# A change to a kernel

A Trainium2 kernel in raw Bass. Each change is traced through the code before it is run; then its result is given, and at the end why.

## The inputs

From the reference program:

~~~python
kernel_name = 'mk_adaln_ffn_d2_seqx_r8_7a10b1'
~~~

The reference program's inputs, by name, type and shape:

~~~text
x: float32 [128, 32, 128]
cond_8: float32 [128, 8]
L0_cond_W_base: float32 [128, 128]
L0_cond_b_base: float32 [128]
L0_cond_As: float32 [8, 16, 128]
L0_cond_Bs: float32 [8, 128, 16]
L0_ffn_weight: float32 [128, 128]
L0_ffn_gamma: float32 [128]
L0_ffn_beta: float32 [128]
L1_cond_skill_gate: float32 [8, 128, 512]
L1_cond_skill_up: float32 [8, 128, 512]
L1_cond_skill_down: float32 [8, 512, 128]
L1_cond_shared_gate: float32 [128, 512]
L1_cond_shared_up: float32 [128, 512]
L1_cond_shared_down: float32 [512, 128]
L1_ffn_w_gate: float32 [384, 128]
L1_ffn_w_up: float32 [384, 128]
L1_ffn_w_down: float32 [128, 384]
~~~

## The kernel

This version passes the check below. Parts that the changes do not touch are left out, as marked.

~~~python
from contextlib import ExitStack
import concourse.bass as bass
from concourse import mybir
F32 = mybir.dt.float32
F32R = mybir.dt.float32r
BF16 = mybir.dt.bfloat16
I32 = mybir.dt.int32
I16 = mybir.dt.int16
U16 = mybir.dt.uint16
U32 = mybir.dt.uint32
ALU = mybir.AluOpType
ACT = mybir.ActivationFunctionType
X = mybir.AxisListType.X
ADD, SUB, MUL = ALU.add, ALU.subtract, ALU.mult
T = 32
E = 8
SL = 8
NT = 39
NSLOT = SL * NT
XR = 4
RM = 12582912.0
J0 = 2
EARLY = J0 + 3
class Queue:
    def __init__(self, sem):
        self.sem, self.n, self.items = sem, 0, []
    def do(self, fn, *waits, sig=True):
        self.n += bool(sig)
        self.items.append((waits, fn, self.sem if sig else None, 1))
        return (self.sem, self.n)
    def dma(self, fn, sem, count, *waits):
        self.items.append((waits, fn, sem, 16))
        return (sem, 16 * count)
    def wait(self, *waits):
        self.items.append((waits, None, None, 0))
    def emit(self, eng):
        seen = {}
        for waits, fn, sem, by in self.items:
            for s, v in waits:
                if v > seen.get(s.name, 0):
                    eng.wait_ge(s, v)
                    seen[s.name] = v
            if fn is not None:
                ins = fn(eng)
                if sem is not None:
                    ins.then_inc(sem, by)
def program(nc, x, cond, Wb, bb, As, Bs, fw, gamma, beta, sg, su, sd, hg, hu, hd, wg, wu, wd, out):
    ctx = ExitStack()
    with ctx:
        base = 16512
        off = [base]
        def at(name, shape, dt, o=None):
            n = 2 if dt in (BF16, I16, U16) else 4
            for d in shape[1:]:
                n *= d
            n = (n + 31) // 32 * 32
            if o is None:
                o = off[0]
                off[0] += n
            assert o + n <= 229344, (name, o + n)
            return nc.alloc_sbuf_tensor_at(name, shape, dt, offset=o)
        def sem(name):
            return ctx.enter_context(nc.semaphore(name))
        ps = ctx.enter_context(nc.psum_tensor("ps", [128, 4096], F32))
# ... lines 65 to 67 left out
        WQ = at("WQ", [128, 9, 128], F32)
        S = at("S", [128, 192], F32)
        S4 = at("S4", [128, 48], F32)
        etI = at("etI", [1, 2, 40], I32)
        ordI = at("ordI", [1, NSLOT], I32)
        sidx = at("sidx", [128, 8], U32)
        R1 = off[0]
        WD = at("WD", [128, 2, E * 512], F32R)
        Wr = at("Wr", [128, 3, 2, 2, 512], F32R)
        RX = off[0]
        XT = at("XT", [128, 2, T, 128], F32R)
        C = at("C", [128, T, 128], F32)
        RH = off[0]
        Gb = at("Gb", [128, 2, 512], F32)
        HbS = at("HbS", [128, 4, 512], F32)
        Hh = at("Hh", [128, 4, 512], F32R)
        Hl = at("Hl", [128, 4, 512], F32R)
        RQ = off[0]
        xg = at("xg", [128, XR, 2, SL * T], F32R)
        Yb = at("Yb", [128, 4, 2, 128], F32)
        off[0] = RQ + 24576
        tern = at("tern", [128, 128], BF16)
        SHh = [at(f"SHh{m}", [128, 512], F32R) for m in range(2)]
        SHl = [at(f"SHl{m}", [128, 512], F32R) for m in range(2)]
        SD = at("SD", [128, 2, 512], F32R)
# ... lines 93 to 119 left out
        etF = at("etF", [1, 40], F32)
        ST = at("ST", [128, 2, 8], F32)
        KC = at("KC", [128, 8], F32)
# ... lines 123 to 129 left out
        BT = at("BT", [128, 128], F32)
# ... lines 131 to 141 left out
        U = at("U", [128, 3, 4096], F32, R1 + 49152)
        G = at("G", [128, 3, 4096], F32, RH)
        tS = at("tS", [128, 4, 1024], F32, R1)
        U_i = at("U_i", [128, 3, 4096], I16, R1)
        UA = at("UA", [128, 12, 1024], I16, R1 + 16384)
# ... lines 147 to 151 left out
        wscr = nc.dram_tensor("wscr", (E * 128, 2048), F32, kind="Internal").ap()
        yscr = nc.dram_tensor("yscr", (SL * NT, 4096), F32, kind="Internal").ap()
        pe, act, dve, pool, sp = (Queue(sem(n)) for n in ("s_pe", "s_act", "s_dve", "s_pool", "s_sp"))
        def tr(o_, i_, id_):
            return lambda e: e.transpose(o_, i_, id_)
        def mm(o_, l, r, start, stop):
            return lambda e: e.matmul(o_, l, r, start=start, stop=stop, skip_group_check=True)
        def cp(o_, i_):
            return lambda e: e.tensor_copy(o_, i_)
        def acp(o_, i_, func=ACT.Copy, **kw):
            return lambda e: e.activation(o_, i_, func, **kw)
        def tt(o_, a, b, op):
            return lambda e: e.tensor_tensor(o_, a, b, op)
        def ts(o_, a, s1, s2, op0, op1=ALU.bypass):
            return lambda e: e.tensor_scalar(o_, a, s1, s2, op0, op1)
        def stt(o_, a, s, b, op0, op1):
            return lambda e: e.scalar_tensor_tensor(out=o_, in0=a, scalar=s, in1=b, op0=op0, op1=op1)
        def red(o_, i_, op, absv=False):
            return lambda e: e.tensor_reduce(o_, i_, X, op, apply_absolute_value=absv)
        def split(src, hi, lo, *waits, free=()):
            a = act.do(acp(hi, src), *waits, *free)
            return a, dve.do(tt(lo, src, hi.bitcast(F32), SUB), a, *waits, *free)
        s_in = [sem(f"s_in{i}") for i in range(8)]
        s_wst = [sem(f"s_wst{i}") for i in range(4)]
# ... lines 176 to 178 left out
        NG = 2 * E
        NR = NG + 3
        def load_w(n):
# ... lines 182 to 192 left out
            else:
                l_stg[n] = sp.dma(lambda e: e.dma_start(dst, src), s_wd[n - NR], 1)
        def opt(d, k):
            return (d[k],) if k in d else ()
        d_rm = dve.do(lambda e: e.memset(S4[:, 36:37], RM))
        d_one = dve.do(lambda e: e.memset(S4[0:1, 40:41], 1.0))
        RMC = S4[:, 36:37]
# ... lines 200 to 204 left out
        for a_, b_ in ((0, 4), (4, 8), (8, 16), (16, 24), (24, 32)):
# ... lines 206 to 218 left out
        k_bc = pool.do(lambda e: e.iota(bcI[:, :], pattern=[[0, 1]], base=0, channel_multiplier=1))
        k0 = pool.do(lambda e: e.memset(tri[:, :], 1.0))
        k_id = pool.do(lambda e: e.affine_select(out=identF[:, :], in_=identF[:, :], compare_op=ALU.not_equal, fill=1.0,
                                                 base=0, pattern=[[-1, 128]], channel_multiplier=1), k0)
        k_tri = pool.do(lambda e: e.affine_select(out=tri[:, :], in_=tri[:, :], compare_op=ALU.is_gt, fill=0.0,
                                                  base=0, pattern=[[1, 128]], channel_multiplier=-1), k0)
        k_ctr = pool.do(ts(ctr[:, :], identF[:, :], 1.0, -1.0 / 128, MUL, ADD), k_id)
        k_kc = pool.do(lambda e: e.memset(KC[:, 0:4], -0.5))
        k_kd = pool.do(lambda e: e.memset(KC[:, 4:5], 1.0 / 128))
        nw, nd = 0, NR
        w_out = {}
        def split_w(count):
            nonlocal nw, nd
            for n in range(nw, min(nw + count, NR)):
                b = n % 8
                if n < NG:
                    hi, lo, free = wst[:, n % 4, 0, :], wst[:, n % 4, 1, :], opt(w_out, n - 4)
                else:
                    m = n - NG
                    hi, lo, free = (SHh[m][:, :], SHl[m][:, :], ()) if m < 2 else (SD[:, 0, :], SD[:, 1, :], ())
                a = act.do(acp(hi, stg[:, b, :]), l_stg[n], *free)
                stg_free[n] = pool.do(tt(lo, stg[:, b, :], hi.bitcast(F32), SUB), a)
                if n < NG:
                    w_out[n] = sp.dma(lambda e, n=n: e.dma_start(
                        wscr[128 * (n // 2):128 * (n // 2) + 128, 1024 * (n % 2):1024 * (n % 2) + 1024],
                        wst[:, n % 4, :, :].bitcast(F32).rearrange("p a h -> p (a h)")), s_wst[n % 4], n // 4 + 1, stg_free[n])
# ... lines 245 to 250 left out
        def split_d(e_):
            ws = slice(512 * e_, 512 * e_ + 512)
            hi, lo = WD[:, 0, ws], WD[:, 1, ws]
            a = act.do(acp(hi, wdr[:, e_, :]), l_stg[NR + e_])
            return pool.do(tt(lo, wdr[:, e_, :], hi.bitcast(F32), SUB), a)
        tok = {}
        def route():
# ... lines 258 to 261 left out
            p_ = pe.do(tr(bank[6][:, 384:512], w2r[:, :], identF[:, :]), a, k_id)
            tok["w2"] = dve.do(cp(w2T[:, :], bank[6][:, 384:512]), p_)
            d_ = dve.do(lambda e: e.reciprocal(S[:, 14:15], S[:, 13:14]), c_e)
            d_ = dve.do(ts(S[:, 16:24], S[:, 16:24], S[:, 14:15], None, MUL), d_)
            a = dve.do(cp(iof[:, :], ioi[:, :]), k_io8)
            d_ = dve.do(lambda e: e.max(S[:, 24:32], S[:, 16:24]), d_)
            yield
            d_i = dve.do(lambda e: e.max_index(sidx[:, :], S[:, 24:32], S[:, 16:24]), d_)
            d_ = dve.do(tt(S[:, 32:33], S[:, 24:25], S[:, 25:26], ADD), d_)
            dve.do(cp(S[:, 40:42], sidx[:, 0:2]), d_i)
            d_ = dve.do(lambda e: e.reciprocal(S[:, 33:34], S[:, 32:33]), d_)
            d2 = (dve.sem, dve.n - 1)
            dve.do(ts(S[:, 48:56], iof[:, 0:8], S[:, 40:41], None, ALU.is_equal), d2)
            d_ = dve.do(ts(S[:, 34:36], S[:, 24:26], S[:, 33:34], None, MUL), d_)
# ... lines 276 to 279 left out
            yield True
            pe.do(mm(bank[6][:, 0:8], tri[:, :], S[:, 64:72], True, True), d4, k_tri, sig=False)
            p_ = pe.do(mm(bank[6][:, 8:16], ones[:, :], S[:, 64:72], True, True))
            yield True
            dve.do(cp(S[:, 72:80], bank[6][:, 0:8]), p_)
            d_ = dve.do(ts(S[:, 80:88], bank[6][:, 8:16], 1.0 / SL, 0.5 - 0.5 / SL, MUL, ADD), p_)
            yield
            d_f = dve.do(red(S[:, 10:11], fwr[:, :], ADD, True), l_fw)
            d_ = dve.do(ts(S[:, 80:88], S[:, 80:88], RM, RM, ADD, SUB), d_)
            yield
            d_ = dve.do(cp(S[:, 88:96], S[:, 80:88]), d_)
            yield
            for i in range(1, E):
                d_ = dve.do(tt(S[:, 88 + i:89 + i], S[:, 87 + i:88 + i], S[:, 88 + i:89 + i], ADD), d_)
                yield
            d_ = dve.do(tt(S[:, 96:104], S[:, 88:96], S[:, 80:88], SUB), d_)
            d5 = dve.do(ts(etF[:, 0:NT], iof[0:1, 0:NT], S[0:1, 88:89], None, ALU.is_ge))
            yield
            d_ = dve.do(stt(S[:, 96:104], S[:, 96:104], float(SL), S[:, 72:80], MUL, ADD), d_)
            yield True
            p_f = pe.do(mm(bank[6][:, 16:17], ones[:, :], S[:, 10:11], True, True), d_f)
            for i in range(1, E - 1):
                yield
                d5 = dve.do(stt(etF[:, 0:NT], iof[0:1, 0:NT], S[0:1, 88 + i:89 + i], etF[:, 0:NT], ALU.is_ge, ADD), d5)
                if i < 3:
                    k = 48 if i == 1 else 56
                    d_ = dve.do(tt(S[:, k:k + 8], S[:, k:k + 8], S[:, 96:104], MUL), d_)
                if i == 3:
                    d_ = dve.do(red(S[:, 42:44].rearrange("p (k a) -> p k a", a=1),
                                    S[:, 48:64].rearrange("p (k e) -> p k e", k=2), ADD), d_)
                if i == 4:
                    for p in range(4):
                        tok["sidx"] = dve.do(ts(sidx[:, 2 * p:2 * p + 2], S[:, 42:44], 4.0, float(p), MUL, ADD), d_)
            yield
            dve.do(ts(tmpP[:, :], iof[:, :], S[:, 42:43], None, ALU.is_equal), d_)
            dve.do(ts(etI[:, 0, 0:NT], etF[:, 0:NT], 512.0, None, MUL), d5)
            tok["et"] = dve.do(ts(etI[:, 1, 0:NT], etF[:, 0:NT], 128.0, None, MUL), d5)
            yield True
            dve.do(cp(bcF[:, :], bcI[:, :]), k_bc)
            d_P = dve.do(stt(Pm[:, :], iof[:, :], S[:, 43:44], tmpP[:, :], ALU.is_equal, ADD), (dve.sem, dve.n - 1))
            yield
            d_ = dve.do(ts(S[:, 44:45], bank[6][:, 16:17], 0.7 / 16384, None, MUL), p_f)
            yield
            d6 = dve.do(ts(S[:, 45:46], S[:, 44:45], -1.0, None, MUL), d_)
            dve.do(ts(tpos[:, :], fwr[:, :], S[:, 44:45], None, ALU.is_gt), d_)
            yield
            d_ = dve.do(ts(tneg[:, :], fwr[:, :], S[:, 45:46], None, ALU.is_lt), d6)
            yield True
            p_ = pe.do(mm(bank[6][0:1, 0:NSLOT], bcF[:, :], Pm[:, :], True, True), d_P)
            d7 = dve.do(tt(tsc[:, :], tpos[:, :], tneg[:, :], ADD), d_)
            d_ = dve.do(tt(tpos[:, :], tpos[:, :], tneg[:, :], SUB), d_)
            yield
            d7 = dve.do(red(S[:, 46:47], tsc[:, :], ADD), d7)
# ... lines 333 to 336 left out
            yield True
            tok["ord"] = dve.do(cp(ordI[:, :], bank[6][0:1, 0:NSLOT]), p_)
            yield True
            pe.do(mm(bank[6][:, 18:20], ones[:, :], S[:, 46:48], True, True), d_, tok["ord"], sig=False)
            p_ = pe.do(tr(bank[6][:, 384:512], tpos[:, :], identF[:, :]), tok["w2"])
            yield True
            d_ = dve.do(ts(S[:, 140:141], bank[6][:, 18:19], 1.0, None, ALU.max), p_)
            tok["tern"] = dve.do(cp(tern[:, :], bank[6][:, 384:512]), p_)
            yield
            d_ = dve.do(lambda e: e.reciprocal(S[:, 141:142], S[:, 140:141]), d_)
# ... lines 347 to 350 left out
        def fill(k=1):
            nonlocal held
            for _ in range(k):
                if not held:
                    held = bool(next(routing, True))
# ... lines 356 to 360 left out
        def cols(j):
            return slice(512 * j, 512 * j + 512)
        def hidden(i):
            if 0 <= i < 8:
                b = i % 3
                pe.do(mm(A1, AsTh[:, :], xTh[:, b, :], True, False), a_xh[i], d_ws[1], *opt(d_hs, i - 1), sig=False)
                pe.do(mm(A1, AsTl[:, :], xTh[:, b, :], False, False), sig=False)
                p_h[i] = pe.do(mm(A1, AsTh[:, :], xTl[:, b, :], False, True), d_xl[i])
                d_hs[i] = dve.do(tt(hs[:, i % 2, :].rearrange("p (t b) -> p t b", t=4), A1.rearrange("p (t b) -> p t b", t=4),
                                    w2T[:, :].rearrange("p (a b) -> p a b", a=1).broadcast_to([128, 4, 128]), MUL),
                                 p_h[i], tok["w2"], *opt(p_z, i - 2))
        def rows():
            for k in range(3):
                p_ = pe.do(mm(AZ[:, k:k + 1], grow[0:1, k, :], S4[0:1, 40:41], True, True), l_gb, d_one, sig=(k == 2))
            d_ = dve.do(cp(S[:, 8:10], AZ[:, 0:2]), p_)
            d_bb = dve.do(cp(S[:, 143:144], AZ[:, 2:3]), p_)
            p_ = pe.do(mm(AV[:, 0:128], bsr[:, :], ctr[:, :], True, True), l_bs)
            tok["bt"] = act.do(acp(BT[:, :], AV[:, 0:128]), p_)
            p_ = pe.do(mm(AZ[:, 8:9], ctr[:, :], S[:, 143:144], True, True), d_bb)
            tok["bc"] = act.do(acp(KC[:, 5:6], AZ[:, 8:9]), p_)
            tok["gb"] = dve.do(tt(KC[:, 6:7], KC[:, 5:6], S[:, 8:9], MUL), tok["bc"])
        def norm_in(i):
            if 0 <= i < 8:
                b = i % 3
                pe.do(mm(AZ, WbTh[:, :], xTh[:, b, :], True, False), a_ws[0], tok["bc"], *opt(a_zg, i - 1), sig=False)
                pe.do(mm(AZ, WbTl[:, :], xTh[:, b, :], False, False), d_ws[0], sig=False)
                pe.do(mm(AZ, WbTh[:, :], xTl[:, b, :], False, False), sig=False)
                p_z[i] = pe.do(mm(AZ, BT[:, :], hs[:, i % 2, :], False, True), tok["bt"], d_hs[i])
                a_sq[i] = act.do(acp(sq[:, i % 2, :], AZ, ACT.Square, bias=KC[:, 5:6]), p_z[i], *opt(p_v, i - 2))
                a_zg[i] = act.do(acp(xnT[:, cols(i)], AZ, ACT.Identity, scale=S[:, 8:9], bias=KC[:, 6:7]), p_z[i], tok["gb"])
        SPLITS = (0, 2, 2, 3, 3, 2, 2, 2, 0, 3, 0, 0)
        for n in range(12):
# ... lines 393 to 430 left out
            if 0 <= i < 8:
                B = AR[i % 2]
# ... lines 433 to 446 left out
        a_wm = (act.sem, act.n)
        d_w01, d_sidx, d_ord, d_et = tok["w01"], tok["sidx"], tok["ord"], tok["et"]
        d_ = dve.do(red(S[:, 180:181], S[:, 184:192], ALU.max), *d_red.values())
        def turn_max(src, B, d_):
            return pe.do(tr(B[0:1, 0:128], src, identF[:, :]), d_)
        def top_max(B, k, p_):
            return dve.do(red(S4[0:1, 41 + k:42 + k], B[0:1, 0:128], ALU.max), p_)
        def spread_max(B, k, d_):
            return pe.do(mm(B[:, 128:129], S4[0:1, 40:41].broadcast_to([1, 128]), S4[0:1, 41 + k:42 + k], True, True), d_, d_one)
        def keep_warm(k, B, w_, x_, *waits):
            for _ in range(k):
                pe.do(mm(B, w_, x_, True, True), *waits, sig=False)
        def allmax(src, B, k, d_, *busy):
            def warm(i):
                if busy:
                    keep_warm(busy[0][i], *busy[1:])
            warm(0)
            p_ = turn_max(src, B, d_)
            warm(1)
            p_ = spread_max(B, k, top_max(B, k, p_))
            warm(2)
            return p_
        k_ = allmax(S[:, 180:181], bank[6], 0, d_, (12, 1, 7), bank[2], WbTh[:, :], xTh[:, 0, :])
        d_ = dve.do(ts(S[:, 182:183], bank[6][:, 128:129], 1e-8, 1.0 / 127, ALU.max, MUL), k_)
        dve.do(lambda e: e.reciprocal(S[:, 183:184], S[:, 182:183]), d_)
        d_sa = dve.do(tt(S[:, 180:181], S[:, 182:183], S[:, 142:143], MUL), d_)
        a_q, p_q, d_q, d_qt = {}, {}, {}, {}
        lastA = (pe.sem, pe.n), (act.sem, act.n)
        fP = {}
        def quant(j):
            c = slice(512 * j, 512 * j + 512)
            a_q[j] = act.do(acp(xnT[:, c], xnT[:, c], ACT.Identity, scale=S[:, 183:184], bias=RMC), d_sa, d_rm)
            d_qt[j] = dve.do(ts(qT[:, c], xnT[:, c], RM, None, SUB), a_q[j], *lastA)
        def product(j):
            c = slice(512 * j, 512 * j + 512)
            for t in range(4):
                p_ = pe.do(mm(bank[5 + j % 3][:, 128 * t:128 * t + 128], qT[:, c][:, 128 * t:128 * t + 128], tern[:, :],
                              True, True), d_qt[j], *opt(fP, j - 3), sig=(t == 3))
            p_q[j] = p_
        def add_x(j):
            xj = X1w[:, 512 * j:512 * j + 512]
            d_q[j] = dve.do(stt(xj, bank[5 + j % 3], S[:, 180:181], xj, MUL, ADD), p_q[j])
        d_xt = []
        def turn_x(j):
            B = bank[5 + j % 3]
            for t in range(4):
                p_ = pe.do(tr(B[:, 128 * t:128 * t + 128], X1[:, 4 * j + t, :], identF[:, :]),
                           d_q[j], sig=(t == 3))
            hi, lo = (XT[:, a, 4 * j:4 * j + 4, :].rearrange("p t b -> p (t b)") for a in range(2))
            a = act.do(acp(hi, B), p_, *lastA, k_wm, d_ord)
            d_ = dve.do(tt(lo, B, hi.bitcast(F32), SUB), a)
            fP[j] = d_
            d_xt.append(d_)
        BG, BU, BY, BX = (bank[0], bank[1]), (bank[2], bank[3]), (bank[4], bank[5]), (bank[6], bank[7])
        fG, fU, fY, fX = [lastA, lastA], [lastA, lastA], [lastA, lastA], [(), ()]
        HK = 4 * J0
        d_hb, p_up, a_up, p_dn, h_lo, d_y, k_g, d_k = {}, {}, {}, {}, {}, {}, {}, {}
        d_c, a_k = [], {}
        free1 = (*lastA, k_wm, d_ord, *w_out.values())
        def place(n):
            return (n if n < HK else n + 2) % 4
        def shared_up(n, *free):
            j, q, b = n // 4, n % 4, n % 2
            xh, xl = (XT[:, a, 4 * j:4 * j + 4, :].rearrange("p t b -> p (t b)") for a in range(2))
            ws = slice(128 * q, 128 * q + 128)
            for m, B in ((0, BG[b]), (1, BU[b])):
                pe.do(mm(B, SHh[m][:, ws], xh, True, False), d_xt[j], k_wm, a_wm, *(fG[b], fU[b])[m], sig=False)
                pe.do(mm(B, SHl[m][:, ws], xh, False, False), sig=False)
                p_up[n] = pe.do(mm(B, SHh[m][:, ws], xl, False, True))
                if m == 0:
                    a_up[n] = act.do(acp(Gb[:, b, :], B, ACT.Gelu_apprx_tanh), p_up[n], *opt(d_hb, n - 2), *free)
                    fG[b] = (a_up[n],)
        def shared_hidden(n, *free):
            d_hb[n] = dve.do(tt(HbS[:, place(n), :], Gb[:, n % 2, :], BU[n % 2], MUL), p_up[n], a_up[n], *opt(h_lo, n - 4), *free)
            fU[n % 2] = (d_hb[n],)
        def shared_split(n, eng, *free):
            a = act.do(acp(Hh[:, place(n), :], HbS[:, place(n), :]), d_hb[n], *opt(p_dn, n - 4), *free)
            h_lo[n] = eng.do(tt(Hl[:, place(n), :], HbS[:, place(n), :], Hh[:, place(n), :].bitcast(F32), SUB), a)
        def flat(A, j, a=0, b=4):
            return A[:, 4 * j + a:4 * j + b, :].rearrange("p t c -> p (t c)")
        def shared_down(m):
            j, q = m // 4, m % 4
            k = 0 if j < J0 else j % 2
            B, ws = BY[k], slice(128 * q, 128 * q + 128)
            hi, lo = Hh[:, place(m), :], Hl[:, place(m), :]
            pe.do(mm(B, SD[:, 0, ws], hi, q == 0, False), h_lo[m], *fY[k], sig=False)
            pe.do(mm(B, SD[:, 1, ws], hi, False, False), sig=False)
            p_ = p_dn[m] = pe.do(mm(B, SD[:, 0, ws], lo, False, q == 3))
            if q == 3:
                if j < EARLY:
                    d_y[j] = act.do(acp(flat(C, j), B), p_, *(free1 if j < J0 else ()))
                else:
                    d_y[j] = dve.do(tt(flat(C, j), B, flat(C, j), ADD), p_, a_k[j])
                fY[k] = (d_y[j],)
        reg, regw = {}, {}
        def expert_of(i):
            def ld(e):
                reg[i] = e.value_load(etI[0:1, 0, i:i + 1], min_val=0, max_val=7 * 512)
            pe.items.append(((d_et,), ld, None, 0))
        s_wr = [sem(f"s_wr{k}") for k in range(3)]
        l_wr, p_unit = {}, {}
        def load_tile(i):
            def ld(e):
                regw[i] = e.value_load(etI[0:1, 1, i:i + 1], min_val=0, max_val=7 * 128)
            sp.items.append(((d_et,), ld, None, 0))
            l_wr[i] = sp.dma(lambda e: e.dma_start(
                Wr[:, i % 3, :, :, :].bitcast(F32).rearrange("p m a h -> p (m a h)"), wscr[bass.ds(regw[i], 128), :]),
                s_wr[i % 3], i // 3 + 1, *(w_out.values() if i == 2 else ()), *((k_wd,) if i == 0 else ()), *opt(p_unit, i - 3))
        expert_of(0)
        def shared_first(n):
            if n < HK:
                shared_up(n, *free1)
                shared_hidden(n, *free1)
            if 1 <= n <= HK:
                shared_split(n - 1, pool if n - 1 < 4 else dve, *free1)
            if 2 <= n < HK + 2:
                shared_down(n - 2)
        for j in range(11):
            if j < 8:
                quant(j)
            if 1 <= j < 9:
                product(j - 1)
            if 2 <= j < 10:
                add_x(j - 2)
            if 3 <= j:
                turn_x(j - 3)
            if 3 <= j:
                k_wd = split_d(j - 3)
            if 4 <= j:
                shared_first(j - 4)
        for n in range(7, HK + 2):
            shared_first(n)
        part1 = [a_q[7], p_q[7], d_xt[7]]
        for i in (2, 0, 1):
            load_tile(i)
        def four_bits():
            Sb = S4[:, 0:36]
            w9 = WQ[:, :, :].rearrange("p k (q i) -> p (k q) i", i=32)
            def wide(c):
                return c.rearrange("p (q a) -> p q a", a=1).broadcast_to([128, 36, 32])
            d_ = dve.do(lambda e: e.tensor_reduce(Sb, w9, X, ALU.max, apply_absolute_value=True), l_r9)
            yield
            d_ = dve.do(ts(Sb, Sb, 1.0 / 7.0, 1e-12, MUL, ALU.max), d_)
            yield
            d_ = dve.do(lambda e: e.reciprocal(S[:, 104:140], Sb), d_)
            yield
            d_ = dve.do(tt(w9, w9, wide(S[:, 104:140]), MUL), d_)
            yield
            d_ = dve.do(ts(WQ[:, :, :], WQ[:, :, :], RM, RM, ADD, SUB), d_)
            yield
            tok["wq"] = dve.do(tt(w9, w9, wide(Sb), MUL), d_)
        bits = four_bits()
        last_of = {n % 4: n for n in range(HK)}
        fH = [tuple(p_dn[last_of[2 * b + u]] for u in range(2)) for b in range(2)]
        fHb = [(h_lo[last_of[u]],) for u in range(2)]
        fGb = [(d_hb[HK - 2 + u],) for u in range(2)]
        fYb = [(), (), (), ()]
        fY[1] = (d_xt[7],)
        fX = [(d_xt[7],), (d_xt[7],)]
        first = tuple(part1)
        regb, k_xg = {}, {}
        def fetch(i):
            def ld(e):
                regb[i] = nc.values_load_multi_w_load_instructions(
                    ordI[0:1, SL * i:SL * i + SL], engines=(mybir.EngineType.Pool,), min_val=0, max_val=127)[1]
            pool.items.append(((d_ord,), ld, None, 0))
            for s in range(SL):
                k_xg[i] = pool.do(lambda e, s=s: e.tensor_copy(
                    xg[:, i % XR, :, T * s:T * s + T], XT[:, :, :, bass.ds(regb[i][s], 1)].rearrange("p a t o -> p a (t o)")),
                    *first, *opt(p_unit, i - XR), sig=(s == SL - 1))
        d_h, h_split = {}, {}
        def unit(i, u):
            xh, xl = (xg[:, i % XR, a, :] for a in range(2))
            pe.wait(k_xg[i], l_wr[i], k_wd, *fG[u], *fU[u])
            for m, B in ((0, BG[u]), (1, BU[u])):
                for q in range(2):
                    cs = slice(256 * u + 128 * q, 256 * u + 128 * q + 128)
                    o_ = B[:, 256 * q:256 * q + 256]
                    wh, wl = (Wr[:, i % 3, m, a, cs] for a in range(2))
                    pe.do(mm(o_, wh, xh, True, False), sig=False)
                    pe.do(mm(o_, wl, xh, False, False), sig=False)
                    p_ = pe.do(mm(o_, wh, xl, False, True), sig=(q == 1))
                if m == 0:
                    a = act.do(acp(Gb[:, u, :], B, ACT.Gelu_apprx_tanh), p_, *(opt(d_h, (i - 1, u)) or fGb[u]))
                    fG[u] = (a,)
            d_h[i, u] = dve.do(tt(HbS[:, u, :], Gb[:, u, :], BU[u], MUL), p_, a, *(opt(h_split, (i - 1, u)) or fHb[u]))
            fU[u] = (d_h[i, u],)
            p_unit[i] = p_
        def split_h(i):
            b = i % 2
            for u in range(2):
                hi, lo = (A[:, 2 * b + u, :] for A in (Hh, Hl))
                a = act.do(acp(hi, HbS[:, u, :]), d_h[i, u], *fH[b])
                h_split[i, u] = dve.do(tt(lo, HbS[:, u, :], hi.bitcast(F32), SUB), a)
        s_y = [sem(f"s_y{k}") for k in range(4)]
        y_tok = [None] * 4
        def half(q, h):
            return slice(256 * (q % 2) + 128 * h, 256 * (q % 2) + 128 * h + 128)
        def down(i):
            b, r = i % 2, i % 4
            for h in range(2):
                Z = BY[b][:, 256 * h:256 * h + 256]
                out_ = Z.rearrange("p (a n) -> p a n", a=2)
                for q in range(4):
                    pe.do(lambda e, q=q, h=h, out_=out_: e.matmul(out_, Hh[:, 2 * b + q // 2, half(q, h)], WD[:, :, bass.ds(reg[i] + 128 * q, 128)],
                                                                    start=(q == 0), stop=False, skip_group_check=True),
                          h_split[i, q // 2], *fY[b], sig=False)
                    p_ = pe.do(lambda e, q=q, h=h, Z=Z: e.matmul(Z[:, 0:128], Hl[:, 2 * b + q // 2, half(q, h)], WD[:, 0, bass.ds(reg[i] + 128 * q, 128)],
                                                                   start=False, stop=(q == 3), skip_group_check=True),
                               sig=(q == 3 and h == 1))
            fH[b] = (p_,)
            return p_
        def sum_y(i, p_):
            b, r = i % 2, i % 4
            for h in range(2):
                d_ = dve.do(red(Yb[:, r, h, :].rearrange("p (n a) -> p n a", a=1),
                                BY[b][:, 256 * h:256 * h + 256].rearrange("p (a n) -> p n a", a=2), ADD), p_, *fYb[r])
            y_tok[r] = sp.dma(lambda e, i=i, r=r: e.dma_start(
                yscr[SL * i:SL * i + SL, :].rearrange("(r s) (t h) -> (s t) r h", r=2, t=T), Yb[:, r, :, :]), s_y[r], i // 4 + 1, d_)
            fYb[r] = (y_tok[r],)
            fY[b] = (d_,)
        p_down = {}
        for i in range(XR):
            fetch(i)
        for i in range(NT + 1):
            if i >= 2:
                sum_y(i - 2, p_down[i - 2])
            if i < NT:
                if i:
                    expert_of(i)
                unit(i, 0)
                unit(i, 1)
                split_h(i)
                if i + 3 < NT:
                    load_tile(i + 3)
                if i + XR < NT:
                    fetch(i + XR)
            else:
                for n in range(HK, HK + 2):
                    shared_up(n, d_h[NT - 1, n % 2])
                    shared_hidden(n)
                shared_split(HK, dve, p_down[NT - 2])
            if i >= 4:
                next(bits, None)
            if i >= 1:
                p_down[i - 1] = down(i - 1)
        sum_y(NT - 1, p_down[NT - 1])
        moe_done = ((pe.sem, pe.n), (dve.sem, dve.n), (act.sem, act.n))
        l_g = {}
        pool.wait(*y_tok, d_sidx, *moe_done)
        for p in (2, 3, 0, 1):
            s_g = sem(f"s_g{p}")
            for k, D in enumerate((G0, G1)):
                l_g[p] = pool.dma(lambda e, k=k, D=D, p=p: e.indirect_dma_start(
                    out=D[:, 8 * p:8 * p + 8, :].rearrange("p t c -> p (t c)"), out_offset=None,
                    in_=yscr.rearrange("n (q c) -> (n q) c", q=4),
                    in_offset=bass.IndirectOffsetOnAxis(ap=sidx[:, 2 * p + k:2 * p + k + 1], axis=0)), s_g, k + 1)
        def weigh(j):
            k_g[j] = act.do(acp(flat(G0, j), flat(G0, j), ACT.Identity, scale=S[:, 38:39]), l_g[j // 2], d_w01)
            d_k[j] = dve.do(stt(flat(G0, j), flat(G1, j), S[:, 39:40], flat(G0, j), MUL, ADD), k_g[j])
        def turn_k(j):
            nonlocal fK
            for t in range(4):
                p_ = pe.do(tr(BX[1][:, 128 * t:128 * t + 128], G0[:, 4 * j + t, :], identF[:, :]), d_k[j], *fK, sig=(t == 3))
            if j < EARLY:
                d_y[j] = dve.do(tt(flat(C, j), BX[1], flat(C, j), ADD), p_, d_y[j])
                fK = (d_y[j],)
            else:
                a_k[j] = act.do(acp(flat(C, j), BX[1]), p_)
                fK = (a_k[j],)
        def largest_c(j):
            d_c.append(dve.do(red(S[:, 184 + j:185 + j], flat(C, j), ALU.max, True), d_y[j]))
        fK = fX[1]
        def turn_wf(g_):
            nonlocal d_wf
            for q in range(3):
                p_ = pe.do(tr(BX[0][:, 128 * q:128 * q + 128], WQ[:, 3 * g_ + q, :], identF[:, :]), *fX[0], *opt(a_wf, g_ - 1),
                           *((d_wf,) if d_wf else ()), tok["wq"], sig=(q == 2))
            src = BX[0][:, 0:384]
            if g_ == 2:
                a_wf[g_] = act.do(acp(WFd[:, :, :].rearrange("p k c -> p (k c)"), src), p_)
                return
            h_ = WFh[:, 3 * g_:3 * g_ + 3, :].rearrange("p k c -> p (k c)")
            l_ = WFl[:, 3 * g_:3 * g_ + 3, :].rearrange("p k c -> p (k c)")
            a_wf[g_], d_wf = split(src, h_, l_, p_)
        a_wf, d_wf = {}, None
        weighs = {16: 5, 18: 6, 20: 7, 22: 0, 24: 1, 25: 2, 27: 3, 28: 4}
        turns = {n + 2: j for n, j in weighs.items()}
        largest = {25: (0,), 26: (5,), 27: (1,), 28: (2,), 30: (3,), 32: (6, 4)}
        for n in range(HK, 34):
            if HK + 2 <= n < 32:
                shared_up(n)
                shared_hidden(n, *moe_done)
            if HK + 1 < n <= 32:
                shared_split(n - 1, dve if n < 17 or n > 30 else pool, *(moe_done if n - 1 >= HK + 2 else (p_down[NT - 2],)))
            if n >= HK + 2:
                shared_down(n - 2)
            if n in turns:
                turn_k(turns[n])
            if n in (11, 12, 13):
                turn_wf(n - 11)
            if n in weighs:
                weigh(weighs[n])
            if n in largest:
                for j in largest[n]:
                    largest_c(j)
        largest_c(7)
        end2 = [(pe.sem, pe.n), (act.sem, act.n), (dve.sem, dve.n), (pool.sem, pool.n)]
        act.do(acp(S[:, 11:12], S[:, 13:14], ACT.Sigmoid))
        SX, IX, SU, IU, SG_, IG, SGQ, S2, I2, S3, I3, SXQ, SGR, TMP, MXC, MXG, MXU, MX2, MX3, RC = range(44, 64)
        GM, UM, G2M, OM = 66, 78, 90, 104
        def col(k):
            return S[:, k:k + 1]
        def slot(s):
            return ps[:, 1024 * s:1024 * s + 1024]
        def sloti(s):
            return slot(s).bitcast(I32)
        Uf = U[:, :, :].rearrange("p k n -> p (k n)")
        Gf = G[:, :, :].rearrange("p k n -> p (k n)")
        def pc(p):
            return slice(1024 * p, 1024 * p + 1024)
        d_ = dve.do(red(col(TMP), S[:, 184:192], ALU.max), *d_c)
        k_ = allmax(col(TMP), bank[7], 1, d_, (7, 1, 8), bank[0], SHh[0][:, 0:128], XT[:, 0, 0:4, :].rearrange("p t b -> p (t b)"))
        d_ = dve.do(ts(col(SX), bank[7][:, 128:129], 1.0 / 32767, 1e-12, MUL, ALU.max), k_)
        d_ix = dve.do(lambda e: e.reciprocal(col(IX), col(SX)), d_)
        d_sxq = dve.do(ts(col(SXQ), col(SX), 1.0 / 32767, None, MUL), d_)
        xch, xcl = {}, {}
        def quant_c(j):
            cs = slice(512 * j, 512 * j + 512)
            hi = XCh[:, cs].bitcast(F32)
            if j % 2:
                c_ = pool.do(ts(C_i[:, cs], flat(C, j), col(IX), 0.0, MUL, ADD), d_ix, *end2)
            else:
                c_ = act.do(acp(C_i[:, cs], flat(C, j), ACT.Identity, scale=col(IX)), d_ix, *end2)
            if j == 0:
                xch[j] = act.do(acp(XCh[:, cs], C_i[:, cs]), c_)
            else:
                xch[j] = pool.do(ts(XCh[:, cs], C_i[:, cs], 1.0, 0.0, MUL, ADD), c_, *end2)
            if j in (3, 5, 7):
                k_ = pool.do(ts(flat(C, j), C_i[:, cs], 1.0, 0.0, MUL, ADD), c_)
                xcl[j] = pool.do(tt(XCl[:, cs], flat(C, j), hi, SUB), xch[j], k_)
            else:
                xcl[j] = dve.do(tt(XCl[:, cs], C_i[:, cs], hi, SUB), xch[j], *end2)
        fs = {s: (*end2, d_sxq) for s in range(4)}
        g_red, u_red = {}, {}
        def piece(q, jp):
            return 4 * q + jp
        def products(w_, q, jp, s):
            wh, wl = WFh[:, 3 * w_ + q, :], WFl[:, 3 * w_ + q, :]
            for h in range(2):
                j, B = 2 * jp + h, bank[2 * s + h]
                cs = slice(512 * j, 512 * j + 512)
                pe.do(mm(B, wh, XCh[:, cs], True, False), xch[j], d_wf, *fs[s], sig=False)
                pe.do(mm(B, wl, XCh[:, cs], False, False), sig=False)
                p_ = pe.do(mm(B, wh, XCl[:, cs], False, True), xcl[j])
            return p_
        def unit(q, jp, s):
            p_, p = products(1, q, jp, s), piece(q, jp)
            a = act.do(acp(Gf[:, pc(p)], slot(s)), p_, *end2)
            fs[s] = (a,)
            return p, a
        def largest_of(D, p, m, tok_):
            return dve.do(red(S[:, m + p:m + p + 1], D[:, pc(p)], ALU.max, True), tok_)
        def scale_of(sc, iv, mx, p_):
            d_ = dve.do(ts(col(sc), mx, col(SXQ), 1e-12, MUL, ALU.max), p_, d_sxq)
            d_ = dve.do(lambda e: e.reciprocal(col(iv), col(sc)), d_)
            return dve.do(tt(col(iv), col(iv), col(SX), MUL), d_)
# ... lines 814 to 824 left out
        HALF = {"a": slice(0, 512), "b": slice(512, 1024)}
# ... lines 826 to 829 left out
        slots, of = [2, 3], {}
        def up_unit(k):
            p_u[k] = products(0, *order[k], k % 2)
        def up_out(k):
            p = piece(*order[k])
            a_u[k] = act.do(acp(Uf[:, pc(p)], slot(k % 2)), p_u[k], *end2)
            fs[k % 2] = (a_u[k],)
            if k == 11:
                slots.append(1)
        def up_max(k):
            p = piece(*order[k])
            u_red[p] = largest_of(Uf, p, UM, a_u[k])
        def gate_q(p):
            of[p] = slots.pop(0)
            a_g[p] = act.do(acp(sloti(of[p]), Gf[:, pc(p)], ACT.Identity, scale=col(IG)), tk["ig"], *fs[of[p]])
        def gate_s(p, h=""):
            c = HALF.get(h, slice(0, 1024))
            a_s[p, h] = act.do(acp(tS[:, p % 4, c], sloti(of[p])[:, c], ACT.Sigmoid, scale=col(SG_)), a_g[p], *opt(k_t, (p - 4, "")))
        def gate_t(p, h=""):
            c = HALF.get(h, slice(0, 1024))
            k_t[p, h] = pool.do(ts(t_i[:, p % 4, c], tS[:, p % 4, c], 65536.0, 0.0, MUL, ADD), a_s[p, h], *opt(d_y2, (p - 4, "")))
        def gate_y(p, h=""):
            c = HALF.get(h, slice(0, 1024))
            d_y2[p, h] = dve.do(tt(Gf[:, pc(p)][:, c], sloti(of[p])[:, c], t_i[:, p % 4, c], MUL), k_t[p, h], a_g[p])
            if h != "a":
                slots.append(of[p])
                fs[of[p]] = (d_y2[p, h],)
        def gate_max(p, h=""):
            m = G2M + p + (h == "b")
            tk["y"] = dve.do(red(S[:, m:m + 1], Gf[:, pc(p)][:, HALF.get(h, slice(0, 1024))], ALU.max, True), d_y2[p, h])
        def u_abs(p):
            a_abs[p] = act.do(acp(UA[:, p, :], Uf[:, pc(p)], ACT.Abs, scale=col(IU)), tk["iu"], p_u[11])
        def u_q(p):
            k_u[p] = pool.do(ts(U_if[:, pc(p)], Uf[:, pc(p)], col(IU), 0.0, MUL, ADD), tk["iu"], *k_t.values(), *opt(o_, p - 8))
        def prod_q(p):
            a_f[p] = act.do(acp(sloti(p % 3), Gf[:, pc(p)], ACT.Abs, scale=col(I2)), d_i2, *fs[p % 3])
        def prod_max(p):
            o_[p] = dve.do(lambda e: e.tensor_tensor_reduce(
                out=unread[:, p % 2, :], in0=sloti(p % 3), in1=UA[:, p, :], scale=1.0, scalar=0.0, op0=MUL, op1=ALU.max,
                accum_out=S[:, OM + p:OM + p + 1]), a_f[p], a_abs[p], *opt(o_, p - 2))
            fs[p % 3] = (o_[p],)
        def gate_turn():
            pe.wait(*fs[3])
            tk["p"] = turn_max(col(MXG), bank[7], d_gm)
        def gate_top():
            tk["p"] = top_max(bank[7], 2, tk["p"])
        def gate_spread():
            tk["p"] = spread_max(bank[7], 2, tk["p"])
        def gate_scale():
            tk["ig"] = scale_of(SG_, IG, bank[7][:, 128:129], tk["p"])
            d_ = dve.do(ts(col(SGQ), col(SG_), 1.0 / 65536, None, MUL), tk["ig"])
            tk["sgr"] = dve.do(ts(col(SGR), col(SGQ), 1.0 / 32767, None, MUL), d_)
        def up_red():
            tk["u"] = dve.do(red(col(MXU), S[:, UM:UM + 12], ALU.max), *u_red.values())
        def up_turn():
            pe.wait(*fs[0])
            tk["u"] = turn_max(col(MXU), bank[1], tk["u"])
        def up_top():
            tk["u"] = top_max(bank[1], 3, tk["u"])
        def up_spread():
            tk["u"] = spread_max(bank[1], 3, tk["u"])
        def up_scale():
            tk["iu"] = scale_of(SU, IU, bank[1][:, 128:129], tk["u"])
            fs[0] = (tk["iu"],)
            slots.append(0)
# ... lines 895 to 898 left out
        def run(text):
            for k in text.split():
                if k in alone:
                    alone[k]()
                elif k[-1] in "ab":
                    steps[k[0]](int(k[1:-1]), k[-1])
                else:
                    steps[k[0]](int(k[1:]))
# ... lines 907 to 911 left out
        d_ = dve.do(red(col(MX2), S[:, G2M:G2M + 13], ALU.max), tk["y"])
        p_ = allmax(col(MX2), bank[7], 4, d_)
        d_s2 = dve.do(ts(col(S2), bank[7][:, 128:129], col(SGR), 1e-12, MUL, ALU.max), p_, tk["sgr"])
        d_ = dve.do(lambda e: e.reciprocal(col(I2), col(S2)), d_s2)
# ... lines 916 to 923 left out
        d_ = dve.do(red(col(MX3), S[:, OM:OM + 12], ALU.max), o_[11])
        p_ = allmax(col(MX3), bank[7], 5, d_, (0, 0, 8), *wx)
        d_ = dve.do(ts(col(S3), bank[7][:, 128:129], col(SGR), 1e-12, MUL, ALU.max), p_, d_i3)
        d_ = dve.do(lambda e: e.reciprocal(col(RC), col(S3)), d_)
# ... lines 928 to 930 left out
        def home(j, t):
            return bank[0 if (j, t // 2) == (7, 1) else j]
        d_st, o_p, used = {}, {}, {}
        PARTS = {0: (0, 1, 2, 3, 4), 1: (0, 2, 4)}
        def signed(j):
            if j < 8:
                used[j] = act.do(acp(Qs[:, j % 2, :, :], G[:, :, 512 * j:512 * j + 512], ACT.Identity, scale=col(I2)), d_i2, *opt(d_st, j - 2))
# ... lines 938 to 951 left out
        def down_o(j):
            for t in range(4):
                c1 = slice(512 * j + 128 * t, 512 * j + 128 * t + 128)
                for q in range(3):
                    p_o[j, t] = pe.do(mm(home(j, t)[:, 128 * t:128 * t + 128], G[:, q, c1], WFd[:, q, :], q == 0, q == 2),
                                      o_p[j, t], a_wf[2], *((d_o[0],) if j == 7 else ()), sig=(q == 2 and t % 2))
        def add_o(j):
            w = 2 if j == 7 else 4
            for t in range(0, 4, w):
                cs = slice(512 * j + 128 * t, 512 * j + 128 * (t + w))
                z = home(j, t)[:, 128 * t:128 * (t + w)]
                d_o[j] = dve.do(stt(X1w[:, cs], z, col(S3), X1w[:, cs], MUL, ADD), p_o[j, t + w - 1])
                l_o[j] = sp.dma(lambda e, cs=cs, t=t, w=w: e.dma_start(
                    out[:, 4 * j + t:4 * j + t + w, :].rearrange("p t c -> p (t c)"), X1w[:, cs]),
                    s_ob[j % 4], j // 4 + 1 + (t > 0), d_o[j])
        for n in range(10):
# ... lines 968 to 971 left out
            if n >= 2:
                add_o(n - 2)
        sp.wait(*(l_o[j] for j in range(4, 8)))
        block = ctx.enter_context(nc.Block())
        @block.sync
        def _(e):
            sp.emit(e)
        @block.gpsimd
        def _(e):
            pool.emit(e)
        @block.scalar
        def _(e):
            act.emit(e)
        @block.vector
        def _(e):
            dve.emit(e)
        @block.tensor
        def _(e):
            pe.emit(e)
_INS = ['x', 'cond_8', 'L0_cond_W_base', 'L0_cond_b_base', 'L0_cond_As', 'L0_cond_Bs', 'L0_ffn_weight', 'L0_ffn_gamma',
        'L0_ffn_beta', 'L1_cond_skill_gate', 'L1_cond_skill_up', 'L1_cond_skill_down', 'L1_cond_shared_gate',
        'L1_cond_shared_up', 'L1_cond_shared_down', 'L1_ffn_w_gate', 'L1_ffn_w_up', 'L1_ffn_w_down']
def kernel(**inputs):
# ... lines 995 to 1000 left out
    for name in _INS:
        a = _np.ascontiguousarray(inputs[name])
        arrays[f"in_{name}_dram"] = a
        args.append(nc.dram_tensor(f"in_{name}_dram", a.shape, _mybir.dt.from_np(a.dtype), kind="ExternalInput").ap())
    args.append(nc.dram_tensor("out_0_dram", (128, 32, 128), _mybir.dt.float32, kind="ExternalOutput").ap())
# ... lines 1006 to 1009 left out
~~~

## The check

Each version is built for the chip and then run in the instruction-level simulator with its race detector on. The run must end, and the outputs must be finite and agree with the reference within bounds. A version can fail by a data race, a semaphore race, a deadlock, NaN or inf, wrong values, a read of memory that it has not written, or a refusal by the build. The simulator fills memory that was never written with NaN and refuses most reads of bytes that still belong to an earlier tile.

## Change 1, to the kernel above

~~~diff
--- before.py
+++ after.py
@@ -16,6 +16,7 @@
 E = 8
 SL = 8
 NT = 39
+NM = 36
 NSLOT = SL * NT
 XR = 4
 RM = 12582912.0
@@ -33,9 +34,17 @@
         return (sem, 16 * count)
     def wait(self, *waits):
         self.items.append((waits, None, None, 0))
-    def emit(self, eng):
-        seen = {}
+    def over(self, load, limit, inner, *waits):
+        box = {}
+        self.items.append((waits, lambda e: box.update(v=load(e)), None, 0))
+        return lambda: self.items.append((box, limit, inner, None))
+    def emit(self, eng, seen=()):
+        seen = dict(seen)
         for waits, fn, sem, by in self.items:
+            if by is None:
+                with eng.If(waits["v"] > fn):
+                    sem.emit(eng, seen)
+                continue
             for s, v in waits:
                 if v > seen.get(s.name, 0):
                     eng.wait_ge(s, v)
@@ -292,7 +301,9 @@
             for i in range(1, E):
                 d_ = dve.do(tt(S[:, 88 + i:89 + i], S[:, 87 + i:88 + i], S[:, 88 + i:89 + i], ADD), d_)
                 yield
+            d_cum = d_
             d_ = dve.do(tt(S[:, 96:104], S[:, 88:96], S[:, 80:88], SUB), d_)
+            dve.do(cp(etF[0:1, NT:NT + 1], S[0:1, 95:96]), d_cum)
             d5 = dve.do(ts(etF[:, 0:NT], iof[0:1, 0:NT], S[0:1, 88:89], None, ALU.is_ge))
             yield
             d_ = dve.do(stt(S[:, 96:104], S[:, 96:104], float(SL), S[:, 72:80], MUL, ADD), d_)
@@ -312,7 +323,7 @@
                         tok["sidx"] = dve.do(ts(sidx[:, 2 * p:2 * p + 2], S[:, 42:44], 4.0, float(p), MUL, ADD), d_)
             yield
             dve.do(ts(tmpP[:, :], iof[:, :], S[:, 42:43], None, ALU.is_equal), d_)
-            dve.do(ts(etI[:, 0, 0:NT], etF[:, 0:NT], 512.0, None, MUL), d5)
+            dve.do(ts(etI[:, 0, 0:NT + 1], etF[:, 0:NT + 1], 512.0, None, MUL), d5)
             tok["et"] = dve.do(ts(etI[:, 1, 0:NT], etF[:, 0:NT], 128.0, None, MUL), d5)
             yield True
             dve.do(cp(bcF[:, :], bcI[:, :]), k_bc)
@@ -520,15 +531,15 @@
             d_hb[n] = dve.do(tt(HbS[:, place(n), :], Gb[:, n % 2, :], BU[n % 2], MUL), p_up[n], a_up[n], *opt(h_lo, n - 4), *free)
             fU[n % 2] = (d_hb[n],)
         def shared_split(n, eng, *free):
-            a = act.do(acp(Hh[:, place(n), :], HbS[:, place(n), :]), d_hb[n], *opt(p_dn, n - 4), *free)
-            h_lo[n] = eng.do(tt(Hl[:, place(n), :], HbS[:, place(n), :], Hh[:, place(n), :].bitcast(F32), SUB), a)
+            a = act.do(acp(Hh[:, n % 4, :], HbS[:, place(n), :]), d_hb[n], *opt(p_dn, n - 4), *free)
+            h_lo[n] = eng.do(tt(Hl[:, n % 4, :], HbS[:, place(n), :], Hh[:, n % 4, :].bitcast(F32), SUB), a)
         def flat(A, j, a=0, b=4):
             return A[:, 4 * j + a:4 * j + b, :].rearrange("p t c -> p (t c)")
         def shared_down(m):
             j, q = m // 4, m % 4
             k = 0 if j < J0 else j % 2
             B, ws = BY[k], slice(128 * q, 128 * q + 128)
-            hi, lo = Hh[:, place(m), :], Hl[:, place(m), :]
+            hi, lo = Hh[:, m % 4, :], Hl[:, m % 4, :]
             pe.do(mm(B, SD[:, 0, ws], hi, q == 0, False), h_lo[m], *fY[k], sig=False)
             pe.do(mm(B, SD[:, 1, ws], hi, False, False), sig=False)
             p_ = p_dn[m] = pe.do(mm(B, SD[:, 0, ws], lo, False, q == 3))
@@ -551,7 +562,7 @@
             sp.items.append(((d_et,), ld, None, 0))
             l_wr[i] = sp.dma(lambda e: e.dma_start(
                 Wr[:, i % 3, :, :, :].bitcast(F32).rearrange("p m a h -> p (m a h)"), wscr[bass.ds(regw[i], 128), :]),
-                s_wr[i % 3], i // 3 + 1, *(w_out.values() if i == 2 else ()), *((k_wd,) if i == 0 else ()), *opt(p_unit, i - 3))
+                *((s_wr[i % 3], i // 3 + 1) if i < NM else (s_wz[i - NM], 1)), *(w_out.values() if i == 2 else ()), *((k_wd,) if i == 0 else ()), *opt(p_unit, i - 3))
         expert_of(0)
         def shared_first(n):
             if n < HK:
@@ -579,6 +590,8 @@
         part1 = [a_q[7], p_q[7], d_xt[7]]
         for i in (2, 0, 1):
             load_tile(i)
+        l_fill = sp.dma(lambda e: e.dma_start(yscr[SL * NM:SL * NT, :], XT[0:SL * (NT - NM), 0, :, :].bitcast(F32).rearrange("p t b -> p (t b)")),
+                        sem("s_fill"), 1, *d_xt)
         def four_bits():
             Sb = S4[:, 0:36]
             w9 = WQ[:, :, :].rearrange("p k (q i) -> p (k q) i", i=32)
@@ -632,18 +645,22 @@
             d_h[i, u] = dve.do(tt(HbS[:, u, :], Gb[:, u, :], BU[u], MUL), p_, a, *(opt(h_split, (i - 1, u)) or fHb[u]))
             fU[u] = (d_h[i, u],)
             p_unit[i] = p_
+        def pair(i):
+            return i % 2 if i < NM else 1
         def split_h(i):
-            b = i % 2
+            b = pair(i)
             for u in range(2):
                 hi, lo = (A[:, 2 * b + u, :] for A in (Hh, Hl))
                 a = act.do(acp(hi, HbS[:, u, :]), d_h[i, u], *fH[b])
                 h_split[i, u] = dve.do(tt(lo, HbS[:, u, :], hi.bitcast(F32), SUB), a)
         s_y = [sem(f"s_y{k}") for k in range(4)]
+        s_z = [sem(f"s_z{k}") for k in range(NT - NM)]
+        s_wz = [sem(f"s_wz{k}") for k in range(NT - NM)]
         y_tok = [None] * 4
         def half(q, h):
             return slice(256 * (q % 2) + 128 * h, 256 * (q % 2) + 128 * h + 128)
         def down(i):
-            b, r = i % 2, i % 4
+            b, r = pair(i), i % 4
             for h in range(2):
                 Z = BY[b][:, 256 * h:256 * h + 256]
                 out_ = Z.rearrange("p (a n) -> p a n", a=2)
@@ -657,40 +674,68 @@
             fH[b] = (p_,)
             return p_
         def sum_y(i, p_):
-            b, r = i % 2, i % 4
+            b, r = pair(i), i % 4
             for h in range(2):
                 d_ = dve.do(red(Yb[:, r, h, :].rearrange("p (n a) -> p n a", a=1),
                                 BY[b][:, 256 * h:256 * h + 256].rearrange("p (a n) -> p n a", a=2), ADD), p_, *fYb[r])
             y_tok[r] = sp.dma(lambda e, i=i, r=r: e.dma_start(
-                yscr[SL * i:SL * i + SL, :].rearrange("(r s) (t h) -> (s t) r h", r=2, t=T), Yb[:, r, :, :]), s_y[r], i // 4 + 1, d_)
+                yscr[SL * i:SL * i + SL, :].rearrange("(r s) (t h) -> (s t) r h", r=2, t=T), Yb[:, r, :, :]), *((s_y[r], i // 4 + 1) if i < NM else (s_z[i - NM], 1)), d_)
             fYb[r] = (y_tok[r],)
             fY[b] = (d_,)
         p_down = {}
         for i in range(XR):
             fetch(i)
-        for i in range(NT + 1):
+        inner = [Queue(sem(n)) for n in ("s_pe2", "s_act2", "s_dve2", "s_pool2", "s_sp2")]
+        outer = (pe, act, dve, pool, sp)
+        def tiles(e):
+            return e.value_load(etI[0:1, 0, NT:NT + 1], min_val=0, max_val=NT * 512)
+        branch = [q.over(tiles, NM * 512, r, d_et) for q, r in zip(outer, inner)]
+        for i in range(NM + 1):
             if i >= 2:
                 sum_y(i - 2, p_down[i - 2])
-            if i < NT:
+            if i < NM:
                 if i:
                     expert_of(i)
                 unit(i, 0)
                 unit(i, 1)
                 split_h(i)
-                if i + 3 < NT:
+                if i + 3 < NM:
                     load_tile(i + 3)
-                if i + XR < NT:
+                if i + XR < NM:
                     fetch(i + XR)
             else:
                 for n in range(HK, HK + 2):
-                    shared_up(n, d_h[NT - 1, n % 2])
+                    shared_up(n, d_h[NM - 1, n % 2])
                     shared_hidden(n)
-                shared_split(HK, dve, p_down[NT - 2])
+                shared_split(HK, dve, p_down[NM - 2])
             if i >= 4:
                 next(bits, None)
             if i >= 1:
                 p_down[i - 1] = down(i - 1)
-        sum_y(NT - 1, p_down[NT - 1])
+        sum_y(NM - 1, p_down[NM - 1])
+        kept = [list(a_) for a_ in (fG, fU, fY, fH, fYb, y_tok)]
+        for b_ in branch:
+            b_()
+        pe, act, dve, pool, sp = inner
+        sp.wait(l_fill)
+        for i in range(NM, NT):
+            fetch(i)
+            load_tile(i)
+            expert_of(i)
+            for u in range(2):
+                if i == NM:
+                    dve.wait(h_lo[HK], *(d_hb[HK + v] for v in range(2)))
+                    act.wait(h_lo[HK], *(d_hb[HK + v] for v in range(2)))
+                unit(i, u)
+            split_h(i)
+            p_down[i] = down(i)
+            sum_y(i, p_down[i])
+        ended = [(q.sem, q.n) for q in inner[:4]] + [y_tok[i % 4] for i in range(NM, NT)]
+        for q in inner:
+            q.wait(*ended)
+        pe, act, dve, pool, sp = outer
+        for a_, k_ in zip((fG, fU, fY, fH, fYb, y_tok), kept):
+            a_[:] = k_
         moe_done = ((pe.sem, pe.n), (dve.sem, dve.n), (act.sem, act.n))
         l_g = {}
         pool.wait(*y_tok, d_sidx, *moe_done)
@@ -738,7 +783,7 @@
                 shared_up(n)
                 shared_hidden(n, *moe_done)
             if HK + 1 < n <= 32:
-                shared_split(n - 1, dve if n < 17 or n > 30 else pool, *(moe_done if n - 1 >= HK + 2 else (p_down[NT - 2],)))
+                shared_split(n - 1, dve if n < 17 or n > 30 else pool, *(moe_done if n - 1 >= HK + 2 else (p_down[NM - 2],)))
             if n >= HK + 2:
                 shared_down(n - 2)
             if n in turns:
~~~

### Trace

1. The diff in order.
   - `NM = 36` is new.
   - `Queue.over` and `emit` gain a branch on a loaded value.
   - `route` copies S[0:1,95] to etF column 39, and the times-512 conversion widens to 40 columns.
   - `shared_split` and `shared_down` index Hh/Hl by `n % 4`, while HbS keeps `place(n)`.
   - `load_tile` uses s_wz for i >= 36.
   - `l_fill` is a new SP DMA from XT to yscr rows 288 to 311, on s_fill.
   - `pair(i)` puts tiles 36 to 38 on Hh[2:4] and bank 5. s_z serves their stores.
   - The main loop stops at 36. Tiles 36 to 38 go to five inner queues. The `kept` lists are restored afterwards.
   - The last hunk names `p_down[NM - 2]`.

2. Tile count. S[88:96] is cumulated, so S[95] is the total number of tiles. etF is [1,40] and etI is [1,2,40], so index 39 fits. The copy into etF[39] waits `d_cum`. It precedes the first `d5` on DVE, and the conversion waits the last `d5`, a higher count of the same semaphore. `tok["et"]` comes one instruction later, so `d_et` covers the widened write. 256 assignments in tiles of 8 give at most 32 + 7 = 39 tiles, so `max_val=NT * 512` holds. Closed.

3. Does the extra DVE instruction upset relative tokens such as `(dve.sem, dve.n - 1)`? The copy is not between such a token and its producer: `d_P` counts back to the instruction before the bcF copy. Closed.

4. Branch emission. `over` stores the loaded value in `box` and later appends `(box, limit, inner, None)`. `emit` tests `by is None` and calls the inner queue's `emit` with a copy of `seen`. Waits recorded inside do not leak into the outer `seen`, so a skipped branch cannot suppress an outer wait. All five engines load the same etI word after `d_et`, so they agree. s_wz and s_z are defined before tile 36 uses them. Rebinding `pe, act, dve, pool, sp` is in the scope that the closures read. No hole here.

5. Hh slots. For n < 8, place(n) = n % 4, so nothing moves. n = 8 now uses Hh[0], and its HbS slot is 10 % 4 = 2. Tile 34 has b = 0 and owns Hh[0:2]; its reader is `down(34)`, and `shared_split(HK, dve, p_down[NM - 2])` waits exactly that. n = 9 takes Hh[1] with the same wait. n = 10 takes Hh[2], last read by `down(35)`, and waits `moe_done`, whose PE count includes that. n = 12 takes Hh[0] and waits `p_dn[8]`. All are covered.

6. Inner tiles against the shared work in flight. `shared_up(8)` and `(9)` used Gb[0:2] and banks 0 to 3. `unit(36, u)` has `pe.wait(..., *fG[u], *fU[u])` with a_up and d_hb of 8 and 9, and inner ACT and DVE wait `d_hb[8]`, `d_hb[9]` and `h_lo[8]`. Hidden values go to HbS[0:2]; shared 8 and 9 sit in HbS[2] and [3]. Hh[2:4] waits `fH[1]` = down(35). Bank 5 waits `fY[1]` = the tile 35 sum. Shared 8's Hh[0] is left alone by pair 1.

7. Inner trips. Tile 36: xg slot 0, p_unit[32]; Wr slot 0, p_unit[33], s_wz0 to 16; Yb slot 0, store on s_z0. Tile 37: Wr slot 1, p_unit[34]; split waits the inner down(36); PE waits the inner sum of 36. Tile 38: Wr slot 2, p_unit[35], s_wz2. Every inner queue ends with waits on the four inner counts and the three stores, so after a taken branch all outer work is ordered behind it. Restoring `kept` is then sound. No cycle appears: inner waits look only at earlier outer or inner instructions.

8. Outer tail when the branch is skipped. `fY[0]` is the tile 34 sum and shared j = 2 uses bank 4. `fY[1]` is the tile 35 sum. y_tok holds tiles 32 to 35, each at count 9 of its s_y. 33 calls to `next(bits)` exceed the six needed. Nothing stale.

9. `l_fill`. The source is XT[0:24, 0], 32·128 = 4096 floats per partition, and the destination is 24 rows of 4096; shapes match. It waits all of `d_xt`, so the bytes are written. Who waits on s_fill? The only line is `sp.wait(l_fill)`, issued after `pe, act, dve, pool, sp = inner`, so it lies inside the conditional queue. With 36 tiles or fewer it does not run.

10. Is the outer path ordered after the fill some other way? The gathers have `pool.wait(*y_tok, d_sidx, *moe_done)`. y_tok carries s_y0 to s_y3, with no s_fill, and `moe_done` is PE, DVE and ACT. The gather's `in_=yscr...` spans rows 288 to 311, the fill's destination, although the selected indices stay below the used tiles. Tile stores are later DMAs on the same SP queue, but the Trainium skill states on DMA that two DMAs through one queue are not ordered in completion and only the full semaphore count shows data landed.

11. The fill's source side. RX = R1 + 32768 + 24576 = R1 + 57344. U starts at R1 + 49152 and is 49152 bytes, so it runs to R1 + 98304 and covers XT's 32768 bytes from R1 + 57344. `up_out` writes U after `end2`, which lists PE, ACT, DVE and Pool. No SP token or s_fill is in it, so the fill's read of XT is unordered with the later write of those bytes. This does not depend on which rows the gather selects.

12. Which path runs? It depends on the drawn routing: 256 assignments over eight experts give about 35 to 36 tiles, so the skipped path is likely. On the taken path the inner `ended` waits cover the fill through SP's store. Whether the detector credits same-queue DMA order is not shown by the code; if it does, a later store's token would hide the gap.

13. Weighing. The conditional machinery, the slot swap and the token restoration hold. The one gap is the fill, whose completion nothing on the skipped path awaits, against the gathers from yscr and the reuse of XT's bytes. Values would be right in practice, since the fill ends long before. The forecast is an unordered access reported by the race detector, with a real chance of a pass if queue order is credited or the branch is taken.

Verdict before the run: it fails with a data race (chance of passing: 45 in 100).

### Result

The version failed with a semaphore race.

~~~text
SemaphoreRace: The program ends on core 0 but no engine of the core is ordered after these semaphore increments. Wait for each on core 0 before the program ends (a plain Pool drain also waits for Pool's own DMAs):
  semaphore $141 s_fill: SP (I-268) (incremented it to 16)
~~~

## Trying a fix

Step 9 found it: s_fill, which SP raises to 16 when `l_fill` completes, is awaited only inside the conditional SP queue. The message shows that path skipped. Pool's wait before the gathers must include `l_fill`; through `end2` it also covers step 11's reuse of XT.

~~~diff
--- before.py
+++ after.py
@@ -739,5 +739,5 @@
         moe_done = ((pe.sem, pe.n), (dve.sem, dve.n), (act.sem, act.n))
         l_g = {}
-        pool.wait(*y_tok, d_sidx, *moe_done)
+        pool.wait(*y_tok, l_fill, d_sidx, *moe_done)
         for p in (2, 3, 0, 1):
             s_g = sem(f"s_g{p}")
~~~

Pool now waits for s_fill at 16 on either path, before the gathers read yscr. Later Pool work feeds `end2`, so writes of U over XT follow the fill's read too. No count or space changes, and the fill waits only on `d_xt`, so no cycle arises. The inner wait stays for the tile stores. The remaining risk is a second fault that the first message hid, such as wrong values or an unordered access at a left-out line. Chance of passing: 85 in 100.

The patched version passed the check.

The pass confirms that the outer wait removes the race; the patched version was not run on a chip. It cures the fault and keeps the whole change. "Pool's wait before the gathers must include `l_fill`" is too strong: an outer SP wait before the tile stores would also order them, through `y_tok`. The taken branch is not proven.

## Why change 1 failed

The rule, which comes from the message, is that some engine must be ordered after each DMA increment before the program ends. Before the change there was no fill: rows 288 to 311 of yscr were written by the stores of tiles 36 to 38, and the outer `y_tok` in `pool.wait` covered those stores.

On a chip nothing on the skipped path waits for the fill's own count, and the Trainium skill's DMA page says that only the full semaphore count shows landed data. Harm there is not run; on that path the selected rows lie below the fill's rows.

The trace in hindsight. Step 9 reached the cause. Step 11's "so the fill's read of XT is unordered with the later write of those bytes" does not follow from the tokens that it lists: `end2`'s Pool count stands after Pool's wait on `y_tok`, and within one ring a later packet's write comes after an earlier packet's read. Nothing is ordered across engines, so that reaches only the engines that the later stores also use. Step 13 then turned it into "an unordered access reported by the race detector" and forecast a data race. It assumed that the detector would report the memory pair, and did not ask what an increment without any waiter on the skipped path means for a check that also lists semaphore races. The printed end of the program, `sp.wait(*(l_o[j] for j in range(4, 8)))`, shows that stores still in flight are awaited on purpose, and the fill's token is absent there.

In step 12, "the inner `ended` waits cover the fill through SP's store" holds, but the doubt whether a later store's token would hide the gap set the chance too high. The message answers that doubt for the increment: Pool waits on `y_tok`, whose stores follow the fill on SP's queue, and still no engine counts as ordered after it. Why no data race was reported instead, no run settles.

The remaining closings, on Hh slots and restored tokens, are consistent with the pass of the patched version. That pass says little about the inner trips, since the message implies that the branch was skipped.

To carry over. When a change moves work into a conditional queue, check for each DMA increment made outside it that some engine is also ordered after it on the path that skips the branch, most plainly by a wait for its count that stands outside. A DMA increment that no engine is ordered after there is a semaphore race at the program's end.
